# A change to a kernel

A Trainium2 kernel in raw Bass. Each change is traced through the code before it is run; then its result is given, and at the end why.

## The inputs

The reference program's inputs, by name, type and shape:

~~~text
L0_attn_hidden_states: float32 [4, 256, 512]
L0_attn_Wq: float32 [4096, 512]
L0_attn_bq: float32 [4096]
L0_attn_Wk: float32 [1024, 512]
L0_attn_bk: float32 [1024]
L0_attn_Wv: float32 [1024, 512]
L0_attn_bv: float32 [1024]
L0_attn_Wo: float32 [512, 4096]
L0_attn_M: float32 [8, 128, 128]
L0_attn_z: float32 [8, 128]
L0_ffn_W_base: float32 [512, 512]
L0_ffn_b_base: float32 [512]
L0_ffn_W_router: float32 [8, 512]
L0_ffn_A: float32 [8, 16, 512]
L0_ffn_B: float32 [8, 512, 16]
L1_attn_in_proj_w: float32 [18560, 512]
L1_attn_conv_w: float32 [10240, 1, 4]
L1_attn_conv_b: float32 [10240]
L1_attn_dt_bias: float32 [128]
L1_attn_A_log: float32 [128]
L1_attn_D: float32 [128]
L1_attn_norm_w: float32 [8192]
L1_attn_out_proj_w: float32 [512, 8192]
L1_ffn_W_up: float32 [512, 512]
L1_ffn_gate_w: float32 [4, 512]
L1_ffn_expert_bias: float32 [4]
L1_ffn_lora_A: float32 [4, 8, 512]
L1_ffn_lora_B: float32 [4, 512, 8]
~~~

## The kernel

This version passes the check below. Parts that the changes do not touch are left out, as marked.

~~~python
import concourse.bass as bass
import numpy as np
from concourse import mybir
from contextlib import ExitStack
F32 = mybir.dt.float32
F32R = mybir.dt.float32r
ALU = mybir.AluOpType
ACT = mybir.ActivationFunctionType
AX = mybir.AxisListType
P = 128
TOKENS, DIM = 1024, 512
NT = TOKENS // P
# ... lines 13 to 16 left out
AH, AG = 8, 4
DEN_EPS = 1e-6
SH, SP_, SG = 128, 64, 8
GH = SH // SG
UH = GH // 2
CT = UH * SP_ // P
# ... lines 23 to 25 left out
TAPS = 4
# ... lines 27 to 30 left out
STEPS = 2 * NT
ORDER = [14, 10, 11, 15, 12, 13, 16, 17, 6, 0, 1, 7, 2, 3, 4, 5, 8, 9]
LEAD = 8
# ... lines 34 to 36 left out
def taken(nc, sems, name):
    sems.append(nc.alloc_semaphore(name))
    return sems[-1]
def mixer_kernel(nc, x_in, wq, bq, wo, mt, z, ffn0, ffn1, w_in, w_dt, par, dt_bias, a_log, w_out, out):
    sems = []
    with ExitStack() as ctx:
        def sb(name, shape, dt=F32):
            return ctx.enter_context(nc.sbuf_tensor(name, shape, dt))
# ... lines 45 to 48 left out
        bank = ctx.enter_context(nc.psum_tensor("bank", [P, 8, HALF], F32))
        ident = sb("ident", [P, P])
# ... lines 51 to 55 left out
        ssm_norm = Norm(nc, ctx, sems, "pn", x, ident, bank, xn=xdt)
        with ExitStack() as inner:
# ... lines 58 to 62 left out
            front_block(nc, front_sems, x, xh, xl, ident, bank, x_in, wq, bq, wo, mt, z, w, ssm_norm, w_bufs, w_in, w_sems)
        nc.clear_and_free_semaphores(front_sems)
        with ExitStack() as inner:
            ssm_block(nc, inner, sems, cleared, w_sems, ssm_norm, x_saved, ident, bank, x, xh, xl, xdt, w_bufs, w_in, w_dt, par, dt_bias,
                      a_log, w_out, ncs_dram, ecs_dram, units_dram, ffn1, out)
class Norm:
    def __init__(self, nc, ctx, sems, tag, x, ident, bank, xn=None):
        self.x, self.ident, self.bank = x, ident, bank
        def sb(name, shape, dt=F32):
            return ctx.enter_context(nc.sbuf_tensor(f"{tag}_{name}", shape, dt))
        def sem(name):
            return taken(nc, sems, (f"{tag}_{name}"))
        self.xn = sb("xn", [P, 2, DIM]) if xn is None else xn
        self.stats = sb("stats", [P, NT, 6])
        self.mv = sb("mv", [P, NT, 2])
        self.small = sb("small", [P, 6, NT])
        self.var_ready = sem("var_ready")
        self.sd_ready = sem("sd_ready")
        self.xn_ready = sem("xn_ready")
        self.turned = sem("turned")
        self.hi_ready = sem("hi_ready")
        self.lo_ready = sem("lo_ready")
# ... lines 85 to 87 left out
def rsqrt_vector(nc, dve, link, small, sd_ready, waits=1):
    dve.wait_ge(sd_ready, waits)
    link(nc.vector.reciprocal(small[:, 2, :], small[:, 1, :]))
    link(nc.vector.tensor_tensor(small[:, 3, :], small[:, 2, :], small[:, 2, :], ALU.mult))
# ... lines 92 to 97 stand in the diff
def three_pass(nc, out, ah, al, bh, bl, first, last):
    nc.tensor.matmul(out, ah, bh, start=first, stop=False)
    nc.tensor.matmul(out, ah, bl, start=False, stop=False)
    return nc.tensor.matmul(out, al, bh, start=False, stop=last)
def front_block(nc, sems, x, xh, xl, ident, bank, x_in, wq, bq, wo, mt, z, w, next_norm, w_bufs,
                w_in, w_sems):
    with ExitStack() as ctx:
        def sb(name, shape, dt=F32):
            return ctx.enter_context(nc.sbuf_tensor("a_" + name, shape, dt))
        def sem(name):
            return taken(nc, sems, ("a_" + name))
        n = Norm(nc, ctx, sems, "a", x, ident, bank, xn=sb("xn", [P, NT // 2, DIM]))
        en = Norm(nc, ctx, sems, "e0n", x, ident, bank, xn=n.xn)
        HT = NT // 2
# ... lines 112 to 179 left out
        hw_ready = sem("hw_ready")
        hw_turned = sem("hw_turned")
        hwt_hi = sem("hwt_hi")
# ... lines 183 to 188 stand in the diff
        def mo_bank(h):
            return 4 if h == 0 else 3
        def out_bank(h, t):
# ... lines 192 to 202 left out
        with nc.Block() as block:
            @block.sync
            def _(sp):
# ... lines 206 to 221 left out
                sp.sem_inc(in_hi, LEAD)
                sp.sem_inc(in_split, LEAD)
                sp.sem_inc(in_loaded[0], 16)
                sp.sem_inc(in_loaded[1], 16)
# ... lines 226 to 228 left out
            def _(pool):
                nc.gpsimd.memset(ident[:], 1.0).then_inc(zeroed, 1)
# ... lines 231 to 272 left out
                pool.wait_ge(en.xn_ready, HT)
# ... lines 274 to 276 left out
                pool.wait_ge(en.xn_ready, NT)
# ... lines 278 to 285 left out
            def _(act):
# ... lines 287 to 292 left out
                def root(n, hf):
                    tiles = slice(hf * HT, (hf + 1) * HT)
                    act.wait_ge(n.var_ready, hf + 1)
                    nc.scalar.activation(n.small[:, 1, tiles], n.small[:, 0, tiles], ACT.Sqrt).then_inc(n.sd_ready, 1)
                def high(n, t, first):
                    act.wait_ge(n.turned, t + 1)
# ... lines 299 to 309 left out
                def elu_parts(h, hf):
# ... lines 311 to 315 left out
                    nc.scalar.activation(expq[:, cols], q, ACT.Relu, bias=bq_neg[:, h:h + 1],
                                         scale=-1.0).then_inc(act_chain, 1)
                    act.wait_ge(act_chain, n_half)
                    nc.scalar.activation(expq[:, cols], expq[:, cols], ACT.Exp, scale=-1.0)
                    nc.scalar.activation(reluq[:, cols], q, ACT.Relu, bias=bq_sb[:, h:h + 1]).then_inc(q_read, 1)
# ... lines 321 to 352 left out
                def scale_out(t):
# ... lines 354 to 357 left out
                    nc.scalar.activation(scaled_slot(t), bank[:, out_bank(AH - 1, t), :], ACT.Copy,
                                         scale=rden[:, (AH - 1) % 2, t:t + 1]).then_inc(scaled, 1)
# ... lines 360 to 362 left out
                def exponential(hf):
                    tiles = slice(hf * HT, (hf + 1) * HT)
                    act.wait_ge(logits_ready, hf + 1)
                    nc.scalar.activation(sel[:, 0, tiles, :], sel[:, 0, tiles, :], ACT.Exp).then_inc(probs_ready, 1)
# ... lines 367 to 372 stand in the diff
                act.wait_ge(in_hi, LEAD)
                scale_out(4)
                scale_out(5)
                root(en, 0)
                scale_out(6)
                scale_out(7)
                for t in range(HT):
                    high(en, t, turn_bank(t))
# ... lines 381 to 385 left out
                root(en, 1)
                high_of_hw(0)
                high(en, 4, turn_bank(4))
                high(en, 5, turn_bank(5))
                in_high(LEAD, 1)
                in_high(LEAD + 1, 2)
                read_a(4)
                high(en, 6, turn_bank(6))
                read_a(5)
                high(en, 7, turn_bank(7))
# ... lines 396 to 401 stand in the diff
                high(next_norm, 2, next_bank(2))
                high_of_hw(1)
                high(next_norm, 3, next_bank(3))
                nc.scalar.activation(eps[:], ident[:, 0:1], ACT.Sqrt)
            @block.vector
            def _(dve):
                count = [0]
                def link(ins):
                    count[0] += 1
                    ins.then_inc(chain, 1)
                    dve.wait_ge(chain, count[0])
# ... lines 413 to 425 left out
                def scale(n, hf):
                    tiles = slice(hf * HT, (hf + 1) * HT)
                    rsqrt_vector(nc, dve, link, n.small[:, :, tiles], n.sd_ready, hf + 1)
                    link(nc.vector.scalar_tensor_tensor(out=n.small[:, 4, tiles], in0=n.mv[:, tiles, 0], scalar=-1.0,
                                                        in1=n.small[:, 5, tiles], op0=ALU.mult, op1=ALU.mult))
                def normalise(n, t):
                    if t >= HT:
                        dve.wait_ge(n.turned, t - HT + 1)
                    nc.vector.tensor_scalar(n.xn[:, t % HT, :], x[:, t, :], n.small[:, 5, t:t + 1],
                                            n.small[:, 4, t:t + 1], ALU.mult, ALU.add).then_inc(n.xn_ready, 1)
                def low(n, t, first):
                    dve.wait_ge(n.hi_ready, t + 1)
                    cols = slice(t * P, (t + 1) * P)
                    nc.vector.tensor_tensor(xl[:, :, cols], bank[:, first, :].rearrange("p (k c) -> p k c", k=KT),
                                            f(xh[:, :, cols]), ALU.subtract).then_inc(n.lo_ready, 1)
# ... lines 441 to 461 left out
                def add_out(h, t):
                    dve.wait_ge(out_done, h * NT + t + 1)
                    first, den = out_bank(h, t), rden[:, h % 2, t:t + 1]
                    if h >= FUSED:
                        nc.vector.scalar_tensor_tensor(
                            out=x[:, t, :], in0=bank[:, first, :], scalar=den,
                            in1=x[:, t, :], op0=ALU.mult, op1=ALU.add).then_inc(added, 1)
                    else:
                        link(nc.vector.tensor_scalar(den, bank[:, first, ZC + h:ZC + h + 1], DEN_EPS, None, ALU.add))
                        link(nc.vector.reciprocal(den, den))
                        halves = x[:, t, :].rearrange("p (a c) -> p a c", a=2)
                        nc.vector.scalar_tensor_tensor(
                            out=halves, in0=bank[:, first:first + 2, 0:ZC], scalar=den,
                            in1=halves, op0=ALU.mult, op1=ALU.add).then_inc(added, 1)
                for i in range(1, AH + 2):
# ... lines 477 to 491 left out
                    if i <= AH:
                        h = i - 1
                        if h >= FUSED:
# ... lines 495 to 499 left out
                            nc.vector.reciprocal(rden[:, h % 2, :], rden[:, h % 2, :]).then_inc(rden_ready, 1)
# ... lines 501 to 548 left out
                def add_mixed(t):
                    dve.wait_ge(mixed_done, t + 1)
                    dve.wait_ge(biased, t + 1)
# ... lines 552 to 557 stand in the diff
                    nc.vector.tensor_scalar(n.xn[:, t, :], x[:, t, :], next_norm.small[:, 5, t:t + 1],
                                            next_norm.small[:, 4, t:t + 1], ALU.mult, ALU.add).then_inc(next_norm.xn_ready, 1)
                link(last)
                variances(en, 0)
                scale(en, 0)
                for t in range(HT):
                    normalise(en, t)
                for t in range(HT):
                    low(en, t, turn_bank(t))
                for t in range(HT, NT):
                    add_low_part(t - HT)
                    dve.wait_ge(pool_added, t - HT + 1)
                    last = en.statistics(nc, t)
# ... lines 571 to 573 left out
                variances(en, 1)
                scale(en, 1)
                normalise(en, 4)
                normalise(en, 5)
                low_of_hw(0)
                normalise(en, 6)
                normalise(en, 7)
                low(en, 4, turn_bank(4))
                low(en, 5, turn_bank(5))
                add_mixed(0)
                add_mixed(1)
# ... lines 585 to 599 stand in the diff
                low(next_norm, 1, next_bank(1))
                low_of_hw(1)
                low(next_norm, 2, next_bank(2))
                add_mixed(4)
                low(next_norm, 3, next_bank(3))
                for t in range(HT + 1, NT):
                    add_mixed(t)
            @block.tensor
            def _(pe):
                def turn_norm(t):
                    pe.wait_ge(n.xn_ready, t + 1)
                    if t >= HT:
                        pe.wait_ge(n.lo_ready, t - HT + 1)
# ... lines 613 to 615 left out
                    last.then_inc(n.turned, 1)
# ... lines 617 to 652 left out
                for hf in range(2):
                    for t in range(hf * HT, (hf + 1) * HT):
                        turn_norm(t)
                    pe.wait_ge(n.lo_ready, (hf + 1) * HT)
# ... lines 657 to 692 left out
                def turn_again(t):
                    pe.wait_ge(en.xn_ready, t + 1)
                    if t == 0:
                        pe.wait_ge(rden_ready, 2)
# ... lines 697 to 703 stand in the diff
                    last.then_inc(en.turned, 1)
                def products(t):
                    pe.wait_ge(en.lo_ready, t + 1)
# ... lines 707 to 712 left out
                    tok = slice(t * P, (t + 1) * P)
# ... lines 714 to 719 left out
                def base(t):
                    if t == 0:
                        pe.wait_ge(w.w_lo, 3)
                    if t < 2:
                        pe.wait_ge(en.lo_ready, t + 3)
# ... lines 725 to 728 left out
                    tok = slice(t * P, (t + 1) * P)
# ... lines 730 to 732 left out
                def turn_hw(hf):
                    pe.wait_ge(hw_ready, (hf + 1) * HT)
                    pe.wait_ge(a_read, 4 if hf == 0 else 8)
                    for q in range(HT):
                        last = nc.tensor.transpose(bank[0:ER, 3, q * P:(q + 1) * P], hw[:, hf * HT + q, :], ident[:])
                    last.then_inc(hw_turned, 1)
                def low_rank(t):
                    hf, cols = t // HT, slice(t % HT * P, (t % HT + 1) * P)
                    pe.wait_ge(hwt_ready, hf + 1)
# ... lines 742 to 748 stand in the diff
                        pe.wait_ge(a_read, NT - 1)
                    if t == 3:
                        pe.wait_ge(next_norm.lo_ready, 1)
                    for k in range(KT):
# ... lines 753 to 759 stand in the diff
                    products(t)
                base(0)
                base(1)
# ... lines 763 to 786 left out
                pe.wait_ge(next_norm.lo_ready, HT)
                pe.wait_ge(in_split, LEAD + 1)
                project_half(nc, bank, in_h, in_l, xh, xl, LEAD, 0)
class ExpertWeights:
    def __init__(self, nc, ctx, sems, tag, w_base, w_a, w_router, w_b, bias, experts, rank):
        self.nc, self.sources = nc, (w_base, w_a, w_router, w_b, bias)
        self.experts, self.ER = experts, experts * rank
        def sb(name, shape, dt=F32):
            return ctx.enter_context(nc.sbuf_tensor(f"{tag}_{name}", shape, dt))
# ... lines 796 to 799 left out
        self.bias = sb("bias", [P, bias.shape[-1]])
# ... lines 801 to 803 left out
    def load(self, sp):
        w_base, w_a, w_router, w_b, bias = self.sources
# ... lines 806 to 809 left out
        sp.dma_start(self.bias[:], bias.to_broadcast([P, bias.shape[-1]])).then_inc(self.loaded, 16)
# ... lines 811 to 829 left out
        last = three_pass(nc, bank[:, 2 * (j % 2) + hf, :], w_h[:, j % 2, k, :], w_l[:, j % 2, k, :],
                          xh[:, k, cols], xl[:, k, cols], k == 0, k == KT - 1)
    return last
def ssm_block(nc, ctx, sems, cleared, w_sems, n, x_saved, ident, bank, acc, xh, xl, xdt, w_bufs, w_in, w_dt, par, dt_bias, a_log, w_out,
              ncs_dram, ecs_dram, units_dram, ffn, out):
    def sb(name, shape, dt=F32):
        return ctx.enter_context(nc.sbuf_tensor("m_" + name, shape, dt))
    def sem(name):
        return taken(nc, sems, ("m_" + name))
# ... lines 839 to 850 left out
    z_h = sb("z_h", [P, 2, CT, P], F32R)
# ... lines 852 to 858 left out
    z_l = sb("z_l", [P, 2, CT, P], F32R)
    wo_raw = sb("wo_raw", [P, WO_BUFS, DIM])
    wo_h = sb("wo_h", [P, CT, DIM], F32R)
    wo_l = sb("wo_l", [P, CT, DIM], F32R)
# ... lines 863 to 869 left out
    bias = sb("bias", [P, 1])
# ... lines 871 to 899 left out
    xn = wo_raw
    spare = w_raw[:].rearrange("p a k c -> p (a k c)")
# ... lines 902 to 910 left out
    csmall = small_part(6 * NT).rearrange("p (i t) -> p i t", i=6)
# ... lines 912 to 955 left out
    gate_done = sem("gate_done")
# ... lines 957 to 980 left out
    acc_added = sem("acc_added")
# ... lines 982 to 990 left out
    csd_ready = sem("csd_ready")
# ... lines 992 to 997 left out
    xn_ready = sem("xn_ready")
# ... lines 999 to 1027 left out
    def at(g, s):
        return g * STEPS + (s + 1 + STEPS)
# ... lines 1030 to 1035 left out
    def gate_at(g, m):
        return g * GATES + ((m // TILES) * GATES + gate_index[m % TILES] + 1 + GATES)
# ... lines 1038 to 1043 left out
    def behind(kind, s):
        return kind != "lead" and (s >= 0 or kind != "first")
# ... lines 1046 to 1053 left out
    def made_in(kind, s):
        if not own(kind):
            return []
        if not paired(kind, s):
            return [s]
# ... lines 1059 to 1064 stand in the diff
        return g + s // STEPS, s % STEPS
    def has_tile(kind, m):
        return kind != "last" if m >= LEAD else kind != "lead"
# ... lines 1068 to 1080 left out
    LAST = SG - 1
    HT = NT // 2
# ... lines 1083 to 1098 left out
    with nc.Block() as block:
        @block.sync
        def _(sp):
            sp.wait_ge(cleared, 1)
            sp.dma_start(dt_raw, w_dt.rearrange("p k h -> p (k h)")).then_inc(dt_loaded, 16)
            for counted in (clamped, decay_ready, mt_ready, x_turned, xdt_ready, diag_done, y_ready, sq_ready,
                            sq_summed, z_ready, zh_ready, zl_ready, out_done, acc_added):
                sp.sem_inc(counted, STEPS)
            for counted in (xdd_ready, off_done, off_ready):
                sp.sem_inc(counted, STEPS // 2)
            for counted in (first_tap, conv_done, silu_done):
                sp.sem_inc(counted, LEAD_CONVS)
            sp.sem_inc(gate_done, LEAD_GATES)
            sp.sem_inc(proj_done, LEAD)
# ... lines 1113 to 1132 left out
            def load_experts():
                sp.wait_ge(z_ready, at(LAST, NT - 1))
                sp.wait_ge(w_split, tile_at(LAST, LEAD - 1))
# ... lines 1136 to 1138 left out
                for part in range(3):
                    sp.dma_start(b_raw[part * ER:(part + 1) * ER, :], w_b).then_inc(ew_loaded, 16)
                sp.dma_start(bias_sb, e_bias.to_broadcast([P, E_N])).then_inc(ew_loaded, 16)
            def load_residual():
                sp.wait_ge(x_stored, 16)
                sp.wait_ge(z_ready, at(LAST, NT - 1))
# ... lines 1145 to 1147 left out
            sp.dma_start(bias[:], dt_bias).then_inc(bias_loaded, 16)
            sp.dma_start(alog[:], a_log).then_inc(bias_loaded, 16)
            sp.dma_start(par_all[:], par).then_inc(par_loaded, 16)
            sp.dma_start(x_saved, acc[:]).then_inc(x_stored, 16)
# ... lines 1152 to 1174 left out
            def step(g, s, kind):
# ... lines 1176 to 1188 left out
                for m in EARLY[s] + LATE[s]:
                    if has_tile(kind, m) and has_tile(kind, m + 5):
                        sp.wait_ge(w_split, tile_at(g, m + 2))
                        sp.sem_inc(load_begun, 1)
# ... lines 1193 to 1201 left out
            for t in range(NT):
                sp.wait_ge(added, t + 1)
                sp.dma_start(out[t], acc[:, t, :]).then_inc(stored, 16)
            sp.wait_ge(stored, 16 * NT)
        @block.gpsimd
        def _(pool):
# ... lines 1208 to 1214 left out
            def prepare(s):
                if s == STEPS - 1:
                    pool.wait_ge(units_stored, 16)
                    pool.wait_ge(unit_loaded[0], 16)
                    nc.gpsimd.memset(acc[:], 0.0).then_inc(acc_zeroed, 1)
# ... lines 1220 to 1245 left out
            def step(g, s, kind):
# ... lines 1247 to 1258 left out
                if kind == "last" and s == NT:
                    pool.wait_ge(z_ready, at(LAST, NT - 1))
                    pool.wait_ge(w_split, tile_at(LAST, LEAD - 1))
# ... lines 1262 to 1277 left out
            def add_residual(t):
                pool.wait_ge(xs_loaded[0], 16)
                pool.wait_ge(scaled, t - 1)
                nc.gpsimd.tensor_tensor(acc[:, t, :], acc[:, t, :], xs[:, t, :], ALU.add).then_inc(residual_added, 1)
            run(step, prepare)
            pool.wait_ge(xn_ready, HT)
            pool.wait_ge(ew_hi, 4)
            pool.wait_ge(sq_summed, at(LAST, STEPS - 1))
# ... lines 1286 to 1289 left out
        def _(act):
# ... lines 1291 to 1293 left out
            def evict(g, m):
                act.wait_ge(proj_done, tile_at(g, m))
                n = m % TILES
                src, dst = both(m).rearrange("p a c -> p (a c)"), place(m)
                free = NT - 1 if n >= LEAD else -1
                if is_conv[n]:
                    act.wait_ge(conv_par_ready, g + (2 if n >= LEAD else 1))
                    act.wait_ge(z_ready if ORDER[n] < 2 else y_ready, at(g, free))
                    w = conv_par(m)
                    nc.scalar.activation(dst, src, ACT.Identity, bias=par_conv[:, w + TAPS:w + TAPS + 1],
                                         scale=par_conv[:, w + TAPS - 1:w + TAPS]).then_inc(first_tap, 1)
                else:
                    if ORDER[n] in (8, 9):
                        act.wait_ge(cb_last_done, g + m // TILES + 2)
                        act.wait_ge(cb_across_done, g + m // TILES + 2)
                    else:
                        act.wait_ge(z_ready, at(g, free))
                    nc.scalar.activation(dst, src, ACT.Silu).then_inc(gate_done, 1)
# ... lines 1312 to 1314 left out
            def decay(g, s):
# ... lines 1316 to 1319 left out
                for h in range(UH):
                    own_row = unit[:, half, NT * UH + t * UH + h:NT * UH + t * UH + h + 1]
                    last = nc.scalar.activation(mt[:, s % ROW_BUFS, h, :], mt[:, s % ROW_BUFS, h, :], ACT.Relu,
                                                bias=own_row)
# ... lines 1324 to 1326 left out
                nc.scalar.activation(slot, slot, ACT.Exp, scale=-1.0).then_inc(decay_ready, 1)
            def wo_high(g, half, k):
# ... lines 1329 to 1332 left out
                nc.scalar.activation(wo_h[:, k, :], wo_raw[:, k % WO_BUFS, :], ACT.Identity,
                                     scale=par_dn[:, nw:nw + 1]).then_inc(wo_hi, 1)
# ... lines 1335 to 1337 left out
            nc.scalar.activation(n.small[:, 1, tiles], n.small[:, 0, tiles], ACT.Sqrt).then_inc(n.sd_ready, 1)
            act.wait_ge(dt_loaded, 16)
            nc.scalar.activation(dt_h, dt_raw.rearrange("p (k h) -> p k h", k=KT), ACT.Copy).then_inc(dt_hi, 1)
            for t in range(HT, NT):
                act.wait_ge(n.turned, t + 1)
# ... lines 1343 to 1345 left out
            def prepare(s):
                if s == NT:
                    act.wait_ge(bias_loaded, 32)
                    nc.scalar.activation(a_pos[:], alog[:], ACT.Exp).then_inc(a_ready, 1)
                    for hf in range(2):
                        cols = slice(hf * HALF, (hf + 1) * HALF)
                        act.wait_ge(dt_mm, hf + 1)
                        nc.scalar.activation(abs_exp[:, cols], bank[:, 4 + hf, :], ACT.Abs,
                                             bias=bias[:, 0:1]).then_inc(abs_ready, 1)
                        act.wait_ge(abs_ready, hf + 1)
                        nc.scalar.activation(abs_exp[:, cols], abs_exp[:, cols], ACT.Exp, scale=-1.0).then_inc(e_ready, 1)
                        nc.scalar.activation(positive[:, cols], bank[:, 4 + hf, :], ACT.Relu,
                                             bias=bias[:, 0:1]).then_inc(positive_ready, 1)
                if s == 13:
                    act.wait_ge(ncs_ready, 1)
                    v = ncs.rearrange("p (b c s) -> p b c s", b=SEQS, c=CHUNKS)
                    nc.scalar.activation(ecs[:], v[:, :, 1, :], ACT.Exp, scale=-1.0)
                    for b in range(SEQS):
                        last = nc.scalar.activation(end[:, b, :], v[:, b, 0, :], ACT.Exp, bias=neg_last[:, b:b + 1])
                    last.then_inc(exps_ready, 1)
            def square_and_high(g, s):
# ... lines 1367 to 1369 left out
                act.wait_ge(z_ready, at(g, s))
                act.wait_ge(out_done, at(g, s - 2))
                nc.scalar.activation(z_h[:, s % 2, :, :], zg[:], ACT.Copy).then_inc(zh_ready, 1)
# ... lines 1373 to 1379 stand in the diff
                if kind == "lead" and s == NT + 2:
                    act.wait_ge(ratio_ready, 1)
                    nc.scalar.activation(square, abs_exp, ACT.Square).then_inc(square_ready, 1)
                    act.wait_ge(square_ready, 1)
                    nc.scalar.activation(series, square, ACT.Copy, scale=1.0 / 13.0).then_inc(square_ready, 1)
# ... lines 1385 to 1389 left out
                if ahead(kind, s + 2) and not (kind == "lead" and s == STEPS - 1):
# ... lines 1391 to 1398 left out
                if kind == "lead" and s == STEPS - 1:
# ... lines 1400 to 1402 left out
                        square_and_high(g, made)
                for m in EARLY[s]:
# ... lines 1405 to 1410 stand in the diff
                        evict(g, m)
                        w_high(g, m + 2)
# ... lines 1413 to 1415 left out
                for m in LATE[s]:
                    if has_tile(kind, m):
                        silu(g, m)
                if kind == "last" and s == NT + 1:
                    act.wait_ge(ew_loaded, 112)
                    act.wait_ge(proj_done, tile_at(LAST, LEAD - 1))
# ... lines 1422 to 1427 left out
                if kind == "last" and s == STEPS - 2:
                    act.wait_ge(crs_ready, 1)
                    for t in (2, 3):
                        nc.scalar.activation(acc[:, t, :], acc[:, t, :], ACT.Identity,
                                             scale=csmall[:, 5, t:t + 1]).then_inc(scaled, 1)
            def root_of_sums(hf):
                act.wait_ge(cvar_ready, hf + 1)
                tiles = slice(hf * HT, (hf + 1) * HT)
                nc.scalar.activation(csmall[:, 1, tiles], csmall[:, 0, tiles], ACT.Sqrt).then_inc(csd_ready, 1)
            def root_of_variance(hf):
                act.wait_ge(nvar_ready, hf + 1)
                tiles = slice(hf * HT, (hf + 1) * HT)
                nc.scalar.activation(n.small[:, 1, tiles], n.small[:, 0, tiles], ACT.Sqrt).then_inc(nsd_ready, 1)
            def high(t):
                act.wait_ge(y_ready, at(LAST, STEPS - 1))
# ... lines 1443 to 1445 left out
            def normalise_by_act(t):
                act.wait_ge(scale_ready, 1)
                act.wait_ge(xn_turned, t - HT + 1)
                nc.scalar.activation(xn[:, t % HT, :], acc[:, t, :], ACT.Identity, bias=n.small[:, 4, t:t + 1],
                                     scale=n.small[:, 5, t:t + 1]).then_inc(xn_by_act, 1)
# ... lines 1451 to 1458 left out
            def lora_high(hf):
                act.wait_ge(hw_turned, hf + 1)
                act.wait_ge(out_done, at(LAST, STEPS - 1))
# ... lines 1462 to 1483 left out
        def _(dve):
            count = [0]
            def link(ins):
                count[0] += 1
                ins.then_inc(chain, 1)
                dve.wait_ge(chain, count[0])
# ... lines 1490 to 1501 left out
            nc.vector.tensor_scalar(n.small[:, 0, tiles], n.mv[:, tiles, 1], LN_EPS, None, ALU.add).then_inc(n.var_ready, 1)
# ... lines 1503 to 1505 left out
            for t in range(HT, NT):
                nc.vector.tensor_scalar(norm_x(t), acc[:, t, :], n.small[:, 5, t:t + 1], n.small[:, 4, t:t + 1],
                                        ALU.mult, ALU.add).then_inc(n.xn_ready, 1)
            dve.wait_ge(cleared, 1)
            for t in range(HT, NT):
# ... lines 1511 to 1516 left out
                nc.vector.tensor_tensor(xl[:, :, cols], bank[:, norm_bank(t), :].rearrange("p (k c) -> p k c", k=KT),
                                        f(xh[:, :, cols]), ALU.subtract).then_inc(n.lo_ready, 1)
# ... lines 1519 to 1593 left out
                        ins.then_inc(tap_chain, 1)
                        dve.wait_ge(tap_chain, (conv_at(g, m) - LEAD_CONVS - 1) * (TAPS - 2) + back)
                ins.then_inc(conv_done, 1)
# ... lines 1597 to 1603 stand in the diff
                half, t = divmod(s, NT)
                dve.wait_ge(unit_loaded[half], (g + 1) * 16)
                dve.wait_ge(x_turned, at(g, s))
# ... lines 1607 to 1612 left out
            def wo_low(g, half, k):
                dve.wait_ge(wo_hi, wo_at(g, half, k))
                nw = 2 * CT + half * CT + k
                nc.vector.scalar_tensor_tensor(out=wo_l[:, k, :], in0=wo_raw[:, k % WO_BUFS, :],
                                               scalar=par_dn[:, nw:nw + 1], in1=f(wo_h[:, k, :]),
# ... lines 1618 to 1663 left out
            def make_z(g, s):
# ... lines 1665 to 1668 left out
                if t == 0:
                    dve.wait_ge(gate_done, gate_at(g, half * LEAD - 1))
                nc.vector.tensor_tensor(zg[:], y[:], gate[:, half, :, t * P:(t + 1) * P],
                                        ALU.mult).then_inc(z_ready, 1)
            def step(g, s, kind):
                half, t = divmod(s, NT)
                if behind(kind, s - 2):
# ... lines 1676 to 1681 stand in the diff
                    dve.wait_ge(w_split, tile_at(LAST, LEAD - 1))
                    for ct in range(CT):
                        nc.vector.tensor_scalar(d_mat[:, ct, :], ident[:], par_dn[:, CT + ct:CT + ct + 1], None,
                                                ALU.mult).then_inc(d_ready, 1)
                    nc.vector.tensor_tensor(stacked, ident[0:2 * AE, 0:AE], ident[0:2 * AE, AE:2 * AE],
# ... lines 1687 to 1723 left out
                if kind == "lead" and s == STEPS - 1:
                    times_dt(g, s + 1)
                if ahead(kind, s + 2):
                    mask(g, s + 2)
                if made_last(kind, s):
                    make_y(g, s)
# ... lines 1730 to 1736 stand in the diff
                    prepare_late(s)
                for m in LATE[s]:
                    if has_tile(kind, m):
                        taps(g, m)
            def variance_of_sums(hf):
                tiles = slice(hf * HT, (hf + 1) * HT)
                dve.wait_ge(ssum_done, hf + 1)
                dve.wait_ge(w_split, tile_at(LAST, LEAD - 1))
                nc.vector.tensor_scalar(csmall[:, 0, tiles], bank[:, 3, tiles], 1.0 / INTER, SSM_EPS,
# ... lines 1746 to 1752 stand in the diff
                    dve.wait_ge(residual_added, t - 1)
                else:
                    dve.wait_ge(combined, t + 1 if t < 2 else t - 1)
                return n.statistics(nc, t)
            def variance(hf, last):
                link(last)
                for t in range(hf * HT, (hf + 1) * HT):
                    last = nc.vector.bn_aggr(n.mv[:, t, :], n.stats[:, t, :])
                link(last)
                tiles = slice(hf * HT, (hf + 1) * HT)
                nc.vector.tensor_scalar(n.small[:, 0, tiles], n.mv[:, tiles, 1], LN_EPS, None,
                                        ALU.add).then_inc(nvar_ready, 1)
            def variance_to_scale(hf):
                tiles = slice(hf * HT, (hf + 1) * HT)
# ... lines 1767 to 1769 left out
            def normalise(t):
                if t >= HT:
                    dve.wait_ge(xn_turned, t - HT + 1)
                nc.vector.tensor_scalar(xn[:, t % HT, :], acc[:, t, :], n.small[:, 5, t:t + 1], n.small[:, 4, t:t + 1],
                                        ALU.mult, ALU.add).then_inc(xn_ready, 1)
# ... lines 1775 to 1778 left out
            def combine(t):
                dve.wait_ge(xs_loaded[t // HT], 16)
                dve.wait_ge(acc_added, at(LAST, NT + t))
                nc.vector.scalar_tensor_tensor(out=acc[:, t, :], in0=acc[:, t, :], scalar=csmall[:, 5, t:t + 1],
                                               in1=xs[:, t, :], op0=ALU.mult, op1=ALU.add).then_inc(combined, 1)
# ... lines 1784 to 1807 left out
            def lora_low(hf):
                dve.wait_ge(hwt_hi, hf + 1)
                middle = slice(ER, 2 * ER)
                nc.vector.tensor_tensor(hwt[middle, hf, :], bank[middle, hf, :], f(hwt[middle, hf, :]),
                                        ALU.subtract).then_inc(hwt_ready, 1)
            def add_experts(t):
# ... lines 1814 to 1823 stand in the diff
            for t in range(HT):
                normalise(t)
            add_out(LAST, STEPS - 1)
# ... lines 1827 to 1832 left out
            combine(4)
            combine(5)
            combine(6)
            combine(7)
# ... lines 1837 to 1841 left out
            dve.sem_inc(scale_ready, 1)
# ... lines 1843 to 1858 left out
        def _(pe):
            def project(g, m, hf):
                if hf == 0:
# ... lines 1862 to 1865 left out
                    else:
                        pe.wait_ge(gate_done, gate_at(g, before))
# ... lines 1868 to 1900 left out
            def across(g, s, kind):
# ... lines 1902 to 1904 left out
                if paired(kind, s):
                    pe.wait_ge(acc_added, at(g, s - 2))
                else:
                    pe.wait_ge(y_ready, at(g, NT - 1))
                for ct in range(CT):
                    last = nc.tensor.matmul(bank[:, across_bank(kind, s), ct * P:(ct + 1) * P], xdd[:, ct * P:(ct + 1) * P],
                                            cb_across[:, s % NT // CHUNKS, :], start=True, stop=True)
                last.then_inc(off_done, 1)
            def add_up(g, s):
# ... lines 1914 to 1930 stand in the diff
                cols = slice(hf * HALF, (hf + 1) * HALF)
                for k in range(KT):
# ... lines 1933 to 1935 left out
            pe.wait_ge(n.lo_ready, HT)
            pe.wait_ge(w_split, tile_at(-1, LEAD + 1))
            project_half(nc, bank, w_h, w_l, xh, xl, LEAD + 1, 0)
            pe.wait_ge(cleared, 1)
            for t in range(HT, NT):
                pe.wait_ge(n.xn_ready, t + 1)
                for k in range(KT):
                    last = nc.tensor.transpose(bank[:, norm_bank(t), k * P:(k + 1) * P],
                                               norm_x(t)[:, k * P:(k + 1) * P], ident[:])
                last.then_inc(n.turned, 1)
            pe.wait_ge(dt_split, 1)
            dt_half(0).then_inc(dt_mm, 1)
            def prepare(s):
                if s == NT:
                    pe.wait_ge(n.lo_ready, NT)
# ... lines 1951 to 1975 left out
            def step(g, s, kind):
# ... lines 1977 to 2005 left out
                    add_up(g, s - 1)
                if kind == "last" and s == STEPS - 4:
# ... lines 2008 to 2013 stand in the diff
                pe.wait_ge(sq_summed, at(LAST, NT + (hf + 1) * HT - 1))
                pe.wait_ge(gate_done, gate_at(LAST, LEAD - 1))
# ... lines 2016 to 2019 left out
            def turn_norm(t):
                if t < HT + 2:
                    pe.wait_ge(xn_ready, t + 1)
                else:
                    pe.wait_ge(xn_by_act, t - HT - 1)
                if t == 2:
                    pe.wait_ge(y_ready, at(LAST, STEPS - 1))
                if t == 3:
                    pe.wait_ge(off_ready, pair(LAST, STEPS - 1))
# ... lines 2029 to 2058 left out
            def base(t, ks=range(KT)):
# ... lines 2060 to 2063 left out
                if t == 1:
                    pe.wait_ge(acc_added, at(LAST, STEPS - 1))
# ... lines 2066 to 2120 left out
    tiles = w[:INTER * 2 + 2 * SG * P].reshape(-1, P, KT, P).transpose(0, 3, 2, 1)
# ... lines 2122 to 2158 left out
~~~

## The check

Each version is built for the chip and then run in the instruction-level simulator with its race detector on. The run must end, and the outputs must be finite and agree with the reference within bounds. A version can fail by a data race, a semaphore race, a deadlock, NaN or inf, wrong values, a read of memory that it has not written, or a refusal by the build. The simulator fills memory that was never written with NaN and refuses most reads of bytes that still belong to an earlier tile.

## Change 1, to the kernel above

~~~diff
--- before.py
+++ after.py
@@ -92,6 +92,14 @@
     link(nc.vector.tensor_tensor(small[:, 4, :], small[:, 3, :], small[:, 0, :], ALU.mult))
     link(nc.vector.tensor_scalar(small[:, 3, :], small[:, 4, :], -0.5, 1.5, ALU.mult, ALU.add))
     link(nc.vector.tensor_tensor(small[:, 5, :], small[:, 2, :], small[:, 3, :], ALU.mult))
+def rsqrt_through_bank(nc, dve, link, small, part, sd_ready, waits):
+    dve.wait_ge(sd_ready, waits)
+    nc.vector.reciprocal(small[:, 2, :], small[:, 1, :])
+    link(nc.vector.reciprocal(part[:, 0, :], small[:, 1, :]))
+    link(nc.vector.tensor_tensor(part[:, 1, :], part[:, 0, :], small[:, 2, :], ALU.mult))
+    link(nc.vector.tensor_tensor(part[:, 2, :], part[:, 1, :], small[:, 0, :], ALU.mult))
+    link(nc.vector.tensor_scalar(part[:, 1, :], part[:, 2, :], -0.5, 1.5, ALU.mult, ALU.add))
+    link(nc.vector.tensor_tensor(small[:, 5, :], part[:, 1, :], small[:, 2, :], ALU.mult))
 def turn_idle(nc, bank, ident, count, spare=7):
     for _ in range(count):
         nc.tensor.transpose(bank[:, spare, 0:P], ident[:], ident[:])
@@ -183,6 +191,8 @@
         hwt_ready = sem("hwt_ready")
         mixed_done = sem("mixed_done")
         mixed = sem("mixed")
+        next_scale = sem("next_scale")
+        next_by_act = sem("next_by_act")
         FUSED = AH - 2
         def q_bank(i, hf):
             return 2 * i + hf if i < 2 else (2 * (i - 2) + hf) % 3
@@ -367,6 +377,11 @@
                 def high_of_hw(hf):
                     act.wait_ge(hw_turned, hf + 1)
                     nc.scalar.activation(hwt_h[:, hf, :], bank[0:ER, 3, :], ACT.Copy).then_inc(hwt_hi, 1)
+                def normalise_by_act(t):
+                    act.wait_ge(next_scale, 1)
+                    act.wait_ge(en.turned, NT)
+                    nc.scalar.activation(n.xn[:, t, :], x[:, t, :], ACT.Identity, bias=next_norm.small[:, 4, t:t + 1],
+                                         scale=next_norm.small[:, 5, t:t + 1]).then_inc(next_by_act, 1)
                 def in_high(m, loads):
                     act.wait_ge(in_loaded[m % W_BUFS], 16 * loads)
                     nc.scalar.activation(in_h[:, m % 2, :, :], in_raw[:, m % W_BUFS, :, :], ACT.Copy).then_inc(in_hi, 1)
@@ -396,6 +411,8 @@
                 read_a(6)
                 root(next_norm, 0)
                 read_a(7)
+                normalise_by_act(2)
+                normalise_by_act(3)
                 exponential(1)
                 high(next_norm, 0, next_bank(0))
                 high(next_norm, 1, next_bank(1))
@@ -552,6 +569,14 @@
                     nc.vector.tensor_tensor(x[:, t, :], x[:, t, :], bank[:, 4 + t % 4, :], ALU.add).then_inc(mixed, 1)
                     dve.wait_ge(mixed, t + 1)
                     return next_norm.statistics(nc, t)
+                def scale_next():
+                    tiles = slice(0, HT)
+                    part = bank[:, 0, 0:3 * HT].rearrange("p (i t) -> p i t", i=3)
+                    rsqrt_through_bank(nc, dve, link, next_norm.small[:, :, tiles], part, next_norm.sd_ready, 1)
+                    link(nc.vector.scalar_tensor_tensor(
+                        out=next_norm.small[:, 4, tiles], in0=next_norm.mv[:, tiles, 0], scalar=-1.0,
+                        in1=next_norm.small[:, 5, tiles], op0=ALU.mult, op1=ALU.mult))
+                    dve.sem_inc(next_scale, 1)
                 def normalise_next(t):
                     if t == 0:
                         dve.wait_ge(en.turned, NT)
@@ -585,15 +610,16 @@
                 add_mixed(2)
                 add_low_part(4)
                 low(en, 6, turn_bank(6))
-                last = add_mixed(3)
                 add_low_part(5)
                 low(en, 7, turn_bank(7))
-                link(last)
+                link(add_mixed(3))
                 add_low_part(6)
                 variances(next_norm, 0)
-                scale(next_norm, 0)
-                for t in range(HT):
-                    normalise_next(t)
+                scale_next()
+                normalise_next(0)
+                normalise_next(1)
+                dve.wait_ge(next_norm.xn_ready, 2)
+                dve.sem_inc(next_norm.xn_ready, 2)
                 add_low_part(7)
                 choose(1)
                 low(next_norm, 0, next_bank(0))
@@ -697,7 +723,7 @@
                     if t in (2, 3):
                         pe.wait_ge(scaled, t - 1)
                     if t >= HT:
-                        pe.wait_ge(en.lo_ready, 2 if t == 4 else t if t >= 6 else 1)
+                        pe.wait_ge(en.lo_ready, 2 if t == 4 else t - 1 if t >= 6 else 1)
                     for k in range(KT):
                         last = nc.tensor.transpose(bank[:, turn_bank(t), k * P:(k + 1) * P],
                                                    en.xn[:, t % HT, k * P:(k + 1) * P], ident[:])
@@ -742,7 +768,10 @@
                     three_pass(nc, bank[:, 4 + t % 4, :], hwt_h[:, hf, cols], hwt_l[:, hf, cols],
                                b_h[:], b_l[:], False, True).then_inc(mixed_done, 1)
                 def turn_next(t):
-                    pe.wait_ge(next_norm.xn_ready, t + 1)
+                    if t < 2:
+                        pe.wait_ge(next_norm.xn_ready, t + 1)
+                    else:
+                        pe.wait_ge(next_by_act, t - 1)
                     if t < 2:
                         pe.wait_ge(en.lo_ready, NT - t)
                     if t == 2:
@@ -753,7 +782,7 @@
                         last = nc.tensor.transpose(bank[:, next_bank(t), k * P:(k + 1) * P],
                                                    n.xn[:, t, k * P:(k + 1) * P], ident[:])
                     last.then_inc(next_norm.turned, 1)
-                turn_idle(nc, bank, ident, 12, spare=3)
+                turn_idle(nc, bank, ident, 26, spare=3)
                 for t in range(HT):
                     turn_again(t)
                 for t in range(HT):
@@ -1059,6 +1088,8 @@
         return [s - 1] if behind(kind, s - 1) else []
     def made_last(kind, s):
         return kind == "last" and s == NT - 1
+    def sum_bank(g, s):
+        return 2 if g == LAST and s == STEPS - 1 else 7
     def across_bank(kind, s):
         return 7 if paired(kind, s) else 5
     def normal(g, s):
@@ -1373,7 +1404,7 @@
             def step(g, s, kind):
                 half, t = divmod(s, NT)
                 for m in EARLY[s]:
-                    if has_tile(kind, m):
+                    if has_tile(kind, m) and not (kind == "last" and s == NT):
                         evict(g, m)
                         if has_tile(kind, m + 2):
                             w_high(g, m + 2)
@@ -1405,6 +1436,7 @@
                     if has_tile(kind, m) and is_conv[m % TILES]:
                         silu(g, m)
                 if made_last(kind, s):
+                    evict(g, LEAD - 1)
                     square_and_high(g, s)
                 for m in LATE[s]:
                     if has_tile(kind, m):
@@ -1597,7 +1629,7 @@
             def add_out(g, s):
                 dve.wait_ge(out_done, at(g, s))
                 dve.wait_ge(acc_zeroed, 1)
-                nc.vector.tensor_tensor(acc[:, s % NT, :], acc[:, s % NT, :], bank[:, 7, :],
+                nc.vector.tensor_tensor(acc[:, s % NT, :], acc[:, s % NT, :], bank[:, sum_bank(g, s), :],
                                         ALU.add).then_inc(acc_added, 1)
             def times_dt(g, s):
                 g, s = g + s // STEPS, s % STEPS
@@ -1676,6 +1708,9 @@
                     add_out(g, s - 2)
                 if kind == "last" and s == STEPS - 3:
                     variance_of_sums(0)
+                if kind == "last" and s == STEPS - 1:
+                    combine(0)
+                    combine(1)
                 if s == NT and kind in ("first", "middle"):
                     copy_conv_par(g + 1)
                 if s == NT - 1 and kind == "last":
@@ -1730,7 +1765,6 @@
                     make_z(g, s)
                 if kind == "last" and s == STEPS - 2:
                     sums_to_scale(0)
-                    combine(0)
                 if s == STEPS - 1 and kind in ("first", "middle"):
                     times_dt(g, s + 1)
                 if kind == "lead":
@@ -1746,7 +1780,12 @@
                                         ALU.mult, ALU.add).then_inc(cvar_ready, 1)
             def sums_to_scale(hf):
                 tiles = slice(hf * HT, (hf + 1) * HT)
-                rsqrt_vector(nc, dve, link, csmall[:, :, tiles], csd_ready, hf + 1)
+                if hf == 0:
+                    part = bank[:, 0, 0:3 * HT].rearrange("p (i t) -> p i t", i=3)
+                    dve.wait_ge(gate_done, gate_at(LAST, LEAD - 1))
+                    rsqrt_through_bank(nc, dve, link, csmall[:, :, tiles], part, csd_ready, 1)
+                else:
+                    rsqrt_vector(nc, dve, link, csmall[:, :, tiles], csd_ready, 2)
                 dve.sem_inc(crs_ready, 1)
             def statistics(t):
                 if t in (2, 3):
@@ -1814,10 +1853,9 @@
                 dve.wait_ge(lora_done, t + 1)
                 nc.vector.tensor_tensor(acc[:, t, :], acc[:, t, :], bank[:, base_bank(t), :], ALU.add).then_inc(added, 1)
             run(step, prepare)
-            add_out(LAST, STEPS - 2)
-            combine(1)
             statistics(0)
             statistics(1)
+            add_out(LAST, STEPS - 2)
             statistics(2)
             variance(0, statistics(3))
             variance_to_scale(0)
@@ -1914,17 +1952,17 @@
                 g, s = g + s // STEPS, s % STEPS
                 half, t = divmod(s, NT)
                 pe.wait_ge(zh_ready, at(g, s))
-                pe.wait_ge(acc_added, at(g, s - 1))
+                pe.wait_ge(acc_added, at(g, s - (2 if g == LAST and s == STEPS - 1 else 1)))
                 if s % 2 == 0 and not (g == LAST and s >= NT):
                     pe.wait_ge(off_ready, pair(g, s + 1))
                 for ct in range(CT):
                     if t == 0:
                         pe.wait_ge(wo_split, wo_at(g, half, ct))
-                    nc.tensor.matmul(bank[:, 7, :], z_h[:, s % 2, ct, :], wo_h[:, ct, :], start=ct == 0, stop=False)
-                    nc.tensor.matmul(bank[:, 7, :], z_h[:, s % 2, ct, :], wo_l[:, ct, :], start=False, stop=False)
+                    nc.tensor.matmul(bank[:, sum_bank(g, s), :], z_h[:, s % 2, ct, :], wo_h[:, ct, :], start=ct == 0, stop=False)
+                    nc.tensor.matmul(bank[:, sum_bank(g, s), :], z_h[:, s % 2, ct, :], wo_l[:, ct, :], start=False, stop=False)
                 pe.wait_ge(zl_ready, at(g, s))
                 for ct in range(CT):
-                    last = nc.tensor.matmul(bank[:, 7, :], z_l[:, s % 2, ct, :], wo_h[:, ct, :], start=False,
+                    last = nc.tensor.matmul(bank[:, sum_bank(g, s), :], z_l[:, s % 2, ct, :], wo_h[:, ct, :], start=False,
                                             stop=ct == CT - 1)
                 last.then_inc(out_done, 1)
             def dt_half(hf):
@@ -2008,6 +2046,8 @@
                     sums(0)
                 if s != STEPS - 1:
                     for m in todo[1:]:
+                        if kind == "lead" and m == LEAD + 6:
+                            turn_idle(nc, bank, ident, 20)
                         project(g, m, 0)
                         project(g, m, 1)
             def sums(hf):
~~~

### Trace

**Step 1. Hunks in order.**
- `rsqrt_through_bank`: new; scratch in `part`, results in `small[:, 2]` and `small[:, 5]`.
- `next_scale`, `next_by_act`: two new front semaphores.
- ACT `normalise_by_act`: writes `n.xn[:, 2..3]` from `x`, placed before `exponential(1)`.
- DVE `scale_next`: `part` is bank 0, 12 columns; tail order changes; `xn_ready` gets +2.
- `turn_again`: waits on `en.lo_ready` for t = 6, 7 drop from 6, 7 to 5, 6.
- `turn_next`: t = 2, 3 wait on `next_by_act`. Idle transposes into bank 3 rise from 12 to 26.
- `sum_bank`: bank 2 for (LAST, 15), otherwise 7; used in `add_out` and `add_up`.
- ACT: `evict(g, 7)` moves from step NT's EARLY loop to the end of step NT-1 in "last".
- `combine(0)` and `combine(1)` move into step 15; `add_out(LAST, 14)` moves after `statistics(1)`.
- `sums_to_scale(0)` uses bank 0; `add_up(LAST, 15)` waits on `acc_added` for s-2.
- 20 idle transposes into bank 7 before tile 14 in "lead".

**Step 2. Arithmetic and operands of the new root.** The old code computes r·r, times variance, -0.5·v+1.5, times r. The new code computes `part0 = r`, `part1 = part0*r`, `part2 = part1*var`, `part1 = -0.5*part2+1.5`, `small5 = part1*r`. The values are the same. Each `tensor_tensor` has one PSUM input and one SBUF input. The Trainium skill's PSUM page allows VectorE at most one PSUM tensor input and 4-byte writes; fp32 meets both.

**Step 3. Is the unlinked reciprocal a hazard?** `nc.vector.reciprocal(small[:, 2, :], ...)` has no increment, and the product reads `small[:, 2]`. Between them stands the linked reciprocal into `part[:, 0]`, whose completion is waited for. The Trainium skill says VectorE's queue is strict FIFO, and that one intervening DVE op removes the stale read. That wait stands between the write and the read.

**Step 4. Does bank 0 belong to somebody at `scale_next`?** `turn_bank` and `next_bank` are left out. `turn_hw` uses bank 3 after `a_read` 4 and 8, so the a-products of tiles 3 and 7 fit bank 3. `turn_next(2)` waits for `a_read` 7, so tile 6 has another bank. Low-rank sums use banks 4 to 7. `turn_next(0)` waits for `en.lo_ready` 8 and `turn_next(1)` for 7, which fits their reusing the banks of turns 7 and 6. Turns in banks 0 and 1 agree with all of this. DVE now runs `low(en, 7)` before `variances` and `scale_next`; that op waits for `hi_ready` 8, so the ACT reads of those banks are over. PE's next write there waits for `next_norm.xn_ready` 1, which follows the last linked read of `part`. The printed waits leave the scratch a quiet window.

**Step 5. Lowered waits in `turn_again`.** Turn 4 waits for 2 (bank of turn 1) and turn 5 for 1. If turn 6 takes the bank of turn 4, it needs low(4), count 5; turn 7 over turn 5 needs count 6. The new values are exactly 5 and 6. The slots `en.xn[:, 2]` and `[:, 3]` are separately guarded by `en.xn_ready` 7 and 8. The bank mapping is unprinted, but nothing shown contradicts it.

**Step 6. Counts of `next_norm.xn_ready`.** `normalise_next(0)` and `(1)` make 1 and 2. DVE waits for 2, then adds 2, giving 4. PE waits for 1 and 2 can only be met by data already written. The second block adds 5 to 8, as its waits `t + 1` for t = 4..7 expect. The `dve.wait_ge` orders the +2.

**Step 7. ACT's share.** `normalise_by_act(2)` waits for `next_scale` 1, incremented after links on `small[:, 5]` and `small[:, 4]`. `x[:, 2]` and `x[:, 3]` were finished by `mixed`, ahead on DVE. The overwritten `n.xn` slots were last read by en turns, closed by `en.turned` 8. `turn_next(2)` waits for 1 and `turn_next(3)` for 2.
Cycle? ACT blocks on `next_scale`; DVE needs `sd_ready`, which ACT's `root(next_norm, 0)` gave before `read_a(7)`. DVE needs nothing of `exponential(1)` until `choose(1)`, after `scale_next`. No cycle.

**Step 8. `add_mixed(3)` later.** It needs `mixed_done` 4 in bank 7. `low(en, 7)` needs turn 7, which now needs only low count 6. `link(add_mixed(3))` keeps statistics complete before `variances`. The wait did not disappear; it moved.

**Step 9. Early eviction of tile 7.** `has_tile("last", 9)` is false, so no `w_high` is lost. `evict(g, 7)` waits for `proj_done` of tile 7 at the end of ACT step 7, ahead of `square_and_high(g, 7)`. Would PE project tile 7 only after `add_up(g, 7)`? `add_up(g, s - 1)` for s = 8 lies in PE step 8; the tile was evicted at the start of ACT step 8, which fits projection in PE step 7. The contents of `EARLY[8]` and `todo` are left out, so this stays a residual risk. `z_ready` at(g, -1) is already met. The eviction count order (tile 7 last among the lead tiles) is unchanged.

**Step 10. Bank 2 for the last sum.** Tile 7 projects into banks 2 and 3 by the printed pattern. `make_z` at t = 0 of half 1 waits for `gate_done` of tile 7, and `zh_ready` for step 15 follows from later z, so the eviction is finished before `add_up(LAST, 15)`. All three matmul groups and `add_out` use `sum_bank`; `start=ct == 0` begins the group in bank 2.
Who writes bank 2 next? DVE reads it at `add_out(LAST, 15)` after normalise 0..3. PE turns 0 and 1 may run earlier; their banks are left out. Turns 2 and 3 wait on `y_ready` and `off_ready`, so they are elsewhere. Products need the lows. Nothing printed places a turn in bank 2.

**Step 11. Bank 0 in `sums_to_scale(0)`.** It waits for `gate_done` of tile 7, the last projection. PE's turn 0 needs `xn_ready` 1, issued long after. Summing of squares uses bank 3. The scratch is separate from it.

**Step 12. Combine order.** At step 15, DVE has done `add_out` 13; `combine(0)` and `(1)` need steps 8 and 9. `combined` becomes 2 before `statistics(0)` and `(1)`, which wait for 1 and 2. Tile 4 waits for 3, as before. `add_out(LAST, 14)` goes to tile 6 and `combine(6)` waits for it. `base(1)` into what was bank 7 waits for `acc_added` of step 15, which implies step 14.

**Step 13. Idle transposes.** The front ones go to bank 3, where 12 already ran. In "lead" no `out_done` or `acc_added` is produced (`sem_inc(counted, STEPS)` supplies them), so bank 7 has no unit sum. Other lead uses of bank 7 are left out.

**Step 14. Weighing.** No printed line gives a certain fault. The riskiest new access is DVE scratch in bank 0, closed by `low(en, 7)` before it and `turn_next(0)`'s `xn_ready` wait after it. Next come bank 2 against the first expert turns and bank 7 in the lead. The forecast is that the version passes; if not, a PSUM race is the likeliest failure.

Verdict before the run: it passes the check (chance of passing: 72 in 100).

### Result

The version passed the check.

## Why change 1 passed

A near version failed with a semaphore race:

~~~text
SemaphoreRace: PE (I-2272) waits for semaphore $102 pn_xn_ready >= 1, which can be met by DVE (I-1179) (incremented it to 1) and also by DVE (I-1181) (incremented it to 4): on hardware the wait may pass after either.
~~~

From that version to this one:

~~~diff
--- before.py
+++ after.py
@@ -619,4 +619,5 @@
                 normalise_next(0)
                 normalise_next(1)
+                dve.wait_ge(next_norm.xn_ready, 2)
                 dve.sem_inc(next_norm.xn_ready, 2)
                 add_low_part(7)
~~~

The easiest place to break is the count kept for tiles that ScalarE now normalises. DVE writes only two of the four slots, then runs `dve.sem_inc(next_norm.xn_ready, 2)` so that later waits for 5 and above still hold.

The increments to 1 and 2 are attached to the `tensor_scalar` instructions in `normalise_next` and fire when these complete. `sem_inc` is a bare increment. The Trainium skill's PSUM page states that a sequencer instruction waits only for earlier instructions to be dispatched, not completed. Without a wait, the bare increment can therefore overtake the writes.

The near version lacked `dve.wait_ge(next_norm.xn_ready, 2)`. Its message shows the PE wait `pn_xn_ready >= 1` open to two increments: I-1179, which brought it to 1, and I-1181, which brought it to 4. I-1179 is likely `normalise_next(0)`, and I-1181 is the `sem_inc`. If the latter came first, `turn_next(0)` could transpose `n.xn[:, 0, :]` before it was written.

With the wait, both attached increments come before the addition, so PE's waits for 1 and 2 can be met only by finished writes. Tiles 2 and 3 are signalled separately through `next_by_act`. The rule comes from the message and that skill page; the chip effect is not run.

The trace in hindsight. Step 6 decided it: it counts 1, 2, then 4, and names `dve.wait_ge` as what orders the +2. It did not say why a bare increment can overtake a compute instruction's own increment; the near version's message shows that hazard.



Steps 4, 5, 9, 10, 12 and 13 rested partly on left-out lines: `turn_bank`, `next_bank`, `EARLY`, `todo`, `base_bank` and the lead's uses of bank 7. The pass settles those doubts for the simulator with its race detector, among them scratch in bank 0, the last sum in bank 2, the early eviction of tile 7 and the idle transposes. It does not settle them for the chip.

To carry over. When a bare `sem_inc` makes up counts behind those that the same engine's earlier compute instructions add to the semaphore on completion, check that the engine first makes sure of their completion by a wait or an explicit drain, or that the bare increment is ordered after the lower waits of the other engines. Without any of these, another engine's lower wait for one of those compute counts can be met by the bare increment before the data is written.
